# A change to a kernel

A Trainium2 kernel in raw Bass. Each change is traced through the code before it is run; then its result is given, and at the end why.

## The inputs

From the reference program:

~~~python
kernel_name = 'mk_macaron_d4_jaxref_r8_8adc66'
~~~

The reference program's inputs, by name, type and shape:

~~~text
L0_attn_x: float32 [4, 512, 128]
L0_attn_w_qkv: float32 [384, 128]
L0_attn_w_out: float32 [128, 128]
L0_attn_rel_emb: float32 [129, 8]
L0_ffn_input_patterns: float32 [1024, 128]
L0_ffn_process_input_weights: float32 [512, 1024]
L0_ffn_process_values: float32 [512, 64]
L0_ffn_output_input_weights: float32 [1024, 64]
L0_ffn_output_patterns: float32 [1024, 128]
L1_attn_Wq: float32 [128, 128]
L1_attn_Wk: float32 [128, 128]
L1_attn_Wv: float32 [128, 128]
L1_attn_Wo: float32 [128, 128]
L1_attn_Wb: float32 [128, 16]
L1_attn_bb: float32 [16]
L1_ffn_in_proj_w: float32 [384, 128]
L1_ffn_in_proj_b: float32 [384]
L1_ffn_out_proj_w: float32 [128, 128]
L1_ffn_out_proj_b: float32 [128]
L1_ffn_gate_w: float32 [8, 128]
L1_ffn_gate_b: float32 [8]
L1_ffn_expert_w: float32 [8, 128, 128]
L1_ffn_expert_b: float32 [8, 128]
L1_ffn_ln1_w: float32 [128]
L1_ffn_ln1_b: float32 [128]
L1_ffn_ln2_w: float32 [128]
L1_ffn_ln2_b: float32 [128]
L2_attn_Wqkv: float32 [384, 128]
L2_attn_Wout: float32 [128, 128]
L2_ffn_router_w: float32 [128, 8]
L2_ffn_router_b: float32 [8]
L2_ffn_w1: float32 [8, 128, 1024]
L2_ffn_b1: float32 [8, 1024]
L2_ffn_w2: float32 [8, 512, 128]
L2_ffn_b2: float32 [8, 128]
L3_attn_Wq: float32 [128, 128]
L3_attn_bq: float32 [128]
L3_attn_Wk: float32 [128, 128]
L3_attn_bk: float32 [128]
L3_attn_Wv: float32 [128, 128]
L3_attn_bv: float32 [128]
L3_attn_Wo: float32 [128, 128]
L3_attn_bo: float32 [128]
L3_ffn_wqkv: float32 [2, 128, 1536]
L3_ffn_q_scale: float32 [2, 64]
L3_ffn_k_scale: float32 [2, 64]
L3_ffn_wo: float32 [2, 512, 128]
L3_ffn_ln_g: float32 [2, 128]
L3_ffn_ln_b: float32 [2, 128]
L3_ffn_w1: float32 [2, 128, 682]
L3_ffn_b1: float32 [2, 682]
L3_ffn_w2: float32 [2, 341, 128]
L3_ffn_b2: float32 [2, 128]
~~~

## The kernel

This version passes the check below. Parts that the changes do not touch are left out, as marked.

~~~python
from contextlib import ExitStack, contextmanager
import numpy as np
import concourse.bass as bass
from concourse import mybir
F32 = mybir.dt.float32
BF16 = mybir.dt.bfloat16
I32 = mybir.dt.int32
ALU = mybir.AluOpType
ACT = mybir.ActivationFunctionType
AX = mybir.AxisListType
P = 128
B, L, D = 4, 512, 128
NT = L // P
H, HD = 16, 8
NI, NP_, DV = 1024, 512, 64
KI, KP = NI // 8, NP_ // 8
NE = 8
HID2 = 512
NC2 = HID2 // P
DEPTH, LH, LHD, WIN = 2, 8, 64, 64
INNER = LH * LHD
HID3 = int(D * 4 * 2 / 3)
NC3 = -(-HID3 // P)
REL = 32
MAX_REL = 64
RW = 256
NEG = -1e30
EPS = 1e-5
VW = 168
EXPERT = 2 * HID2 + NC2 * D + 2 * NC2 + D
PLACES = 5
PT = 2 * NT
TILES = PT + NE - 1
# ... lines 34 to 40 stand in the diff
     ("l1f_ln1_w", D), ("l1f_ln1_b", D), ("l1f_ln2_w", D), ("l1f_ln2_b", D),
     ("l1a_qkvb", 3 * D + H), ("l1a_out", 4 * D)],
    [("l2f_rw", NE), ("l2a_qkv", 3 * D), ("l2a_out", D)],
    [("l3a_qkv", 3 * D), ("l3a_out", D), ("l3f_qkv", DEPTH * 3 * INNER), ("l3f_wo", DEPTH * 4 * D),
     ("l3f_w1", DEPTH * 2 * HID3), ("l3f_b1", DEPTH * 2 * NC3), ("l3f_w2", DEPTH * NC3 * D),
     ("l3f_lng", DEPTH), ("l3f_lnb", DEPTH)],
]
L0_COLS = NI + 4 * DV + 3 * D + D
STREAM = [("piw_T", 8 * NP_), ("oiw_T", NI), ("op", 8 * D)]
ROWS = [[("l1f_exp_b", NE * D)],
        [("l1f_qkv_b", 3 * D), ("l1f_out_b", D), ("l1f_gate_b", NE), ("l1a_bb", H), ("l2f_rb", NE)],
        [("l3a_qkv_b", 3 * D), ("l3a_out_b", D), ("l3f_b2", DEPTH * D)]]
ROW_COLS = NE * D
def offsets(fields):
    at, out = 0, {}
    for name, n in fields:
        out[name] = (at, n)
        at += n
    return out, at
class Buffers:
    pass
class Count:
    def __init__(self):
        self.n = 0
    def up(self, by=1):
        self.n += by
        return self.n
class Notes:
    def __init__(self, nc):
        self.nc, self.made = nc, []
    def __call__(self, name):
        self.made.append(self.nc.alloc_semaphore(f"{name}_{self.nc.next_id()}"))
        return self.made[-1]
class SetNotes:
    def __init__(self, held):
        self.held, self.n = held, 0
    def __call__(self, name):
        self.n += 1
        return self.held[self.n - 1]
SET = 40
def nothing(eng):
    pass
class Left:
    def __init__(self, kind, done, **parts):
        self.kind, self.done, self.parts = kind, done, parts
    def seen_by(self, kind):
        return self if kind == self.kind else Left(kind, self.done)
    def __call__(self, eng, part):
        self.parts.get(part, self.done)(eng)
class Ends:
    def __init__(self):
        self.pre = self.core = self.post = self.read = nothing
        self.lane, self.left, self.kept = None, Left(None, nothing), {}
class Lane:
# ... lines 95 to 99 left out
        self.note, self.filled, self.taken = notes, notes("filled"), notes("taken")
# ... lines 101 to 108 left out
    after, parts = stream
# ... lines 110 to 120 left out
def started(name, eng, streams):
    steps = [program(stream, name, eng) for stream in streams]
    for step in steps:
        next(step, None)
# ... lines 125 to 164 left out
def fillers(nc, m, bank, n):
    out = m.ps[:, bank, L - FILL:L].rearrange("p (a b) -> p a b", b=P)
    def tensor(pe):
        for _ in range(n):
            yield 0.0
            nc.tensor.matmul(out, m.identb, m.identb.unsqueeze(1).to_broadcast([P, FILL // P, P]), start=True, stop=True)
# ... lines 171 to 194 left out
def add_row_to_all(nc, m, out, name, a=0, b=None):
    i, at, n = m.row_at[name]
    n = (n if b is None else b) - a
    row = m.rowparts[:, at + a:at + a + n].unsqueeze(1).to_broadcast([P, NT, n])
    return nc.tensor.matmul(out.rearrange("p (t n) -> p t n", t=NT), m.three[:, i, :], row, start=False, stop=True,
                            skip_group_check=True)
def bank(m, i, n=512):
    return m.ps[:, i, 0:n]
def heads8(ap):
    return ap.rearrange("p t (h e) -> p t h e", e=HD)
def v_heads(v):
    return v[:, :, 0:9 * H].rearrange("p t (h e) -> p t h e", e=9)
def norm_notes(lane):
    return lane.note("norm_step"), lane.note("pow_done"), lane.note("norm_ready")
def normalize(nc, m, lane, src, dst, ready=None, gain=None, shift=None, out_T=None, col_gain=None, col_shift=None,
              begun=None, again=0, held=None):
    w = lane.w
    norm_step, pow_done, norm_ready = held or norm_notes(lane)
    f = lane.fills(1) if out_T is not None else None
    def vector(dve):
        yield 0.0
        n = Count()
        if begun is not None:
            begun(dve)
        if again > 0:
            n.up(again * (2 * NT + 1))
            dve.wait_ge(norm_ready, again * NT)
        if ready is not None:
            dve.wait_ge(*ready)
        for t in range(NT):
            nc.vector.bn_stats(w.st6[:, t, :], src[:, t, :]).then_inc(norm_step, 1)
            n.up()
        yield 1.0
        dve.wait_ge(norm_step, n.n)
        for t in range(NT):
            nc.vector.bn_aggr(w.mv[:, t, :], w.st6[:, t, :]).then_inc(norm_step, 1)
            n.up()
        yield 1.5
        dve.wait_ge(norm_step, n.n)
        nc.vector.tensor_scalar(w.ve[:, 0:NT], w.mv[:, :, 1], EPS, None, ALU.add).then_inc(norm_step, 1)
        n.up()
        yield 3.5
        dve.wait_ge(pow_done, again + 1)
        for t in range(NT):
            ins = nc.vector.tensor_scalar(dst[:, t, :], src[:, t, :], w.mv[:, t, 0:1], w.rstd[:, t:t + 1],
                                          ALU.subtract, ALU.mult)
            if gain is None:
                ins.then_inc(norm_ready, 1)
            else:
                ins.then_inc(norm_step, 1)
        if gain is not None:
            yield 4.5
            dve.wait_ge(norm_step, n.up(NT))
            nc.vector.tensor_tensor(dst, dst, gain.unsqueeze(1).to_broadcast([P, NT, D]), ALU.mult).then_inc(norm_step, 1)
            yield 5.5
            dve.wait_ge(norm_step, n.up())
            nc.vector.tensor_tensor(dst, dst, shift.unsqueeze(1).to_broadcast([P, NT, D]),
                                    ALU.add).then_inc(norm_ready, NT)
# ... lines 253 to 259 stand in the diff
            pe.wait_ge(lane.taken, f)
        for t in range(NT):
            pe.wait_ge(norm_ready, again * NT + (NT if gain is not None else t + 1))
            ins = nc.tensor.transpose(lane.at[:, t * P:(t + 1) * P], dst[:, t, :], m.weight["ident"])
        ins.then_inc(lane.filled, 1)
    def scalar(act):
        yield 6.0 if gain is None else 8.5
        act.wait_ge(lane.filled, f + 1)
        if col_gain is None:
            nc.scalar.copy(out_T, lane.at).then_inc(lane.taken, 1)
        else:
            nc.scalar.activation(out_T, lane.at, ACT.Identity, bias=col_shift, scale=col_gain).then_inc(lane.taken, 1)
    span = (7.0 if gain is None else 10.0) if out_T is not None else (5.0 if gain is None else 7.0)
    if out_T is None:
        lane.add(span, vector=vector, gpsimd=gpsimd)
    else:
        lane.add(span, vector=vector, gpsimd=gpsimd, tensor=tensor, scalar=scalar)
    return norm_ready
def turn_tok(nc, m, lane, src, out_T, ready):
    f = lane.fills(1)
    def tensor(pe):
        yield 0.0
        pe.wait_ge(*ready)
        if f > 0:
            pe.wait_ge(lane.taken, f)
        for t in range(NT):
            ins = nc.tensor.transpose(lane.at[:, t * P:(t + 1) * P], src[:, t, :], m.weight["ident"])
        ins.then_inc(lane.filled, 1)
    def scalar(act):
        yield 1.5
        act.wait_ge(lane.filled, f + 1)
        nc.scalar.copy(out_T, lane.at).then_inc(lane.taken, 1)
    lane.add(2.5, tensor=tensor, scalar=scalar)
def project_heads(nc, m, lane, a, srcs, row, q_dst, k_dst, V, q_scale, first_use=True):
    free = a.free
    f = lane.fills(NT)
    def tensor(pe):
        for t in range(NT):
            yield 2.0 * t
            if f + t > 0:
                pe.wait_ge(lane.taken, f + t)
            for src_T, weight, s, z in srcs:
                ins = nc.tensor.matmul(lane.at[:, s:z], src_T[:, t * P:(t + 1) * P], weight[:, s:z],
                                       start=s == 0, stop=True, skip_group_check=s > 0)
            if row is not None:
                ins = add_row(nc, m, lane.at[:, 0:srcs[-1][3]], row, 0, srcs[-1][3], skip_group_check=True)
            ins.then_inc(lane.filled, 1)
    def scalar(act):
        for t in range(NT):
            yield 2.0 * t + 1.0
            act.wait_ge(lane.filled, f + t + 1)
            nc.scalar.activation(q_dst[:, t, :], lane.at[:, 0:D], ACT.Copy, scale=q_scale)
            nc.scalar.copy(k_dst[:, t, :], lane.at[:, D:2 * D])
            if t == 0:
# ... lines 314 to 325 left out
def stack_parts(nc, m, lane, a, raw, stkq, stkk, res, ready, first_q=True, first_k=True):
# ... lines 327 to 375 left out
    lane.add(7.5, vector=vector, scalar=scalar, gpsimd=gpsimd)
# ... lines 377 to 398 left out
    lane.add(0.1, gpsimd=gpsimd)
    return (cleared, 1) if first_use else None
def turn_stacks(nc, m, lane, a, stkk, ready, cleared=None, once=False, on_vector=(1, 3, 5, 7)):
# ... lines 402 to 434 left out
    lane.pairs = pairs
    if on_vector:
        lane.add(17.0, tensor=tensor, scalar=scalar, vector=vector)
    else:
        lane.add(17.0, tensor=tensor, scalar=scalar)
    return lane.taken, f + 8
def rope_heads(nc, m, lane, x, o, tmp, groups, interleaved, ready):
    products, turned = lane.note("products"), lane.note("roped")
    full = [P, NT, groups, 4]
    def vector(dve):
        x1, x2 = x[:, :, :, 0:HD:2], x[:, :, :, 1:HD:2]
        c = m.weight["rope_cos"].rearrange("p (t i) -> p t i", t=NT).unsqueeze(2).to_broadcast(full)
        s = m.weight["rope_sin"].rearrange("p (t i) -> p t i", t=NT).unsqueeze(2).to_broadcast(full)
# ... lines 448 to 481 left out
    lane.add(5.0, tensor=tensor, vector=vector)
    return lane.taken, f + 1
def divide(nc, m, lane, otok, ot):
# ... lines 485 to 494 left out
    def vector(dve):
        for t in range(NT):
# ... lines 497 to 500 left out
            nc.vector.reciprocal(inv, o[:, :, HD]).then_inc(inverted, 1)
            dve.wait_ge(inverted, t + 1)
            nc.vector.tensor_tensor(ot[:, t, :].rearrange("p (h e) -> p h e", e=HD), o[:, :, 0:HD],
                                    inv.unsqueeze(2).to_broadcast([P, H, HD]), ALU.mult).then_inc(lane.taken, 1)
    lane.add(8.5, tensor=tensor, vector=vector)
# ... lines 506 to 533 left out
    lane.add(5.0, tensor=tensor, scalar=scalar, vector=vector)
# ... lines 535 to 538 left out
def gates(nc, m, lane, src_T, weight, row, k, keep_probability, sel, again=0, held=None):
    w = lane.w
    f = lane.fills(1)
    exped, gate_step, chosen = held or gate_notes(lane)
    lg = lane.at[:, 0:NT * NE].rearrange("p (t e) -> p t e", t=NT)
    full = [P, NT, NE]
# ... lines 545 to 557 left out
    def vector(dve):
# ... lines 559 to 564 left out
        nc.vector.tensor_tensor(w.gl[:, :, :], lg, w.g4[:, 0:NT].unsqueeze(2).to_broadcast(full),
# ... lines 566 to 570 left out
        nc.vector.reciprocal(w.g4[:, 2 * NT:3 * NT], w.g4[:, NT:2 * NT]).then_inc(gate_step, 1)
        dve.wait_ge(gate_step, n.up())
        nc.vector.tensor_tensor(w.gl[:, :, :], w.gp[:, :, :],
                                w.g4[:, 2 * NT:3 * NT].unsqueeze(2).to_broadcast(full), ALU.mult).then_inc(gate_step, 1)
        yield 4.5
        dve.wait_ge(gate_step, n.up())
        other, own = w.gl[:, :, :].unsqueeze(2).to_broadcast(wide), w.gl[:, :, :].unsqueeze(3).to_broadcast(wide)
# ... lines 578 to 581 left out
        tri8 = m.weight["tri8"].unsqueeze(1).to_broadcast([P, NT, NE * NE])
# ... lines 583 to 597 left out
    lane.add(7.5, tensor=tensor, scalar=scalar, vector=vector)
# ... lines 599 to 635 left out
    normalize(nc, m, lane, m.x[b], s.h, out_T=s.hT)
# ... lines 637 to 681 left out
def l0_ffn_core(nc, m, note, a, b, l, before):
    c, w = m.l0f, m.rank_core
    row_in, row, columns, shifted, exped, proc, agg_in, agg, outs_in = (note(n) for n in (
        "row_in", "row", "columns", "shifted", "exped", "proc", "agg_in", "agg", "outs_in"))
# ... lines 686 to 696 left out
    def tensor(pe):
# ... lines 698 to 711 left out
        for i in range(CP):
            ins = nc.tensor.matmul(m.ps[0:DV, 1, 1:2], m.weight["ones"][:, 0:DV], w.wv[:, i:i + 1],
# ... lines 714 to 724 left out
    def scalar(act):
# ... lines 726 to 730 left out
        act.wait_ge(shifted, 1)
# ... lines 732 to 736 left out
    def vector(dve):
# ... lines 738 to 746 left out
        nc.vector.tensor_reduce(m.nm[:, 0:1], w.row, AX.X, ALU.max, negate=True).then_inc(shifted, 1)
# ... lines 748 to 755 left out
        nc.vector.reciprocal(m.aggv[0:DV, 1:2], m.ps[0:DV, 1, 1:2]).then_inc(agg_step, 1)
# ... lines 757 to 764 left out
def l0_ffn_post(nc, m, lane, a, b, l):
# ... lines 766 to 791 left out
    def vector(dve):
# ... lines 793 to 801 left out
        nc.vector.scalar_tensor_tensor(out=m.x[b], in0=lane.at[:, 0:D].unsqueeze(1).to_broadcast([P, NT, D]), scalar=0.5,
                                       in1=m.x[b], op0=ALU.mult, op1=ALU.add).then_inc(lane.taken, 1)
    lane.add(26.0, tensor=tensor, scalar=scalar, vector=vector)
    return lane.done
FULL, CAUSAL, BLOCK32 = range(3)
def attend8(nc, m, note, a, kind, before):
# ... lines 808 to 852 left out
    def nm_of(unit):
        at, step = unit[0][0] * NT + unit[0][1], NT if len(unit) > 1 and unit[0][1] == unit[1][1] else 1
        return m.nm[:, at:at + (len(unit) - 1) * step + 1:step]
    def tensor(pe):
        def score(i):
# ... lines 858 to 865 left out
            if kind == BLOCK32:
                nc.tensor.matmul(b, m.identb, m.negblock.unsqueeze(1).to_broadcast([P, NT, P]),
# ... lines 868 to 873 left out
            if kind == CAUSAL:
                n = len(unit)
                ins = nc.tensor.matmul(b[:, 0:n * nk].rearrange("p (n k) -> p n k", n=n)[:, :, nk - P:nk], m.identb,
                                       m.negcausal.unsqueeze(1).to_broadcast([P, n, P]), start=False, stop=True,
# ... lines 878 to 890 left out
        def shifted_score(i):
# ... lines 892 to 898 left out
            if kind == BLOCK32:
                nc.tensor.matmul(b, m.negblock, m.identb.unsqueeze(1).to_broadcast([P, NT, P]),
# ... lines 901 to 907 left out
            if kind == CAUSAL:
                n = len(unit)
                ins = nc.tensor.matmul(b[:, 0:n * w].rearrange("p (n k) -> p n k", n=n)[:, :, 0:P], m.negcausal,
                                       m.identb.unsqueeze(1).to_broadcast([P, n, P]), start=False, stop=True,
# ... lines 912 to 1031 left out
    normalize(nc, m, lane, m.x[b], s.h, out_T=s.hT)
# ... lines 1033 to 1074 left out
    lane.add(14.0, tensor=tensor, scalar=scalar, sync=sync, vector=vector)
# ... lines 1076 to 1080 left out
def l0_attn_core(nc, m, note, a, b, l, before):
    units = [(g, half) for g in range(4) for half in range(2)]
# ... lines 1083 to 1087 left out
    scores, added, least, shifted, exps, turned, pT_ready, av, o_out = (note(n) for n in (
        "scores", "added", "least", "shifted", "exps", "turned", "pT_ready", "av", "o_out"))
# ... lines 1090 to 1114 left out
    def tensor(pe):
        def score(i):
            g, half = units[i]
# ... lines 1118 to 1120 left out
            if half == 0:
                nc.tensor.matmul(out[:, 0:BK], m.identb, m.far, start=True, stop=True)
            for n, at, _, _ in blocks(half):
                for j in range(4):
                    q, k = score_rows(a, 4 * g + j)
                    keys = (k[:, 0:BQ].unsqueeze(1).to_broadcast([P, 2, BQ]) if n == 0 else
# ... lines 1127 to 1138 left out
        def weigh(u):
            g, half = units[u]
            pe.wait_ge(pT_ready, u + 1)
            if half == 0 and g >= 1:
                pe.wait_ge(o_out, g)
            for n, at, v, row in blocks(half):
# ... lines 1145 to 1161 left out
    def vector(dve):
        for i in range(U):
            g, half = units[i]
# ... lines 1165 to 1167 left out
            dve.wait_ge(rel_in[2 * (g % NREL) + half], 16 * 4 * (g // NREL + 1))
            if i >= NPR:
                dve.wait_ge(turned, i - NPR + 1)
            nc.vector.tensor_tensor(p, bank(m, S[i % 2]), rel[:, g % NREL, half * L:(half + 1) * L], ALU.add).then_inc(added, 1)
# ... lines 1172 to 1176 left out
            nc.vector.tensor_tensor(eight(p), eight(p), lows(i).unsqueeze(2).to_broadcast([P, 8, BK]),
                                    ALU.subtract).then_inc(shifted, 1)
    def scalar(act):
        for i in range(U + WEIGH + 1):
            if i < U:
                yield i + 1.4
                act.wait_ge(shifted, i + 1)
# ... lines 1184 to 1206 left out
    lane.read = divided
    return lane.done
def l1_ffn_pre(nc, m, lane, a, b, l):
# ... lines 1210 to 1214 left out
    roped = rope_heads(nc, m, lane, heads8(y), heads8(s.h), tmp, H, True, (norm_ready, NT))
    turn_tok(nc, m, lane, y, s.hT2, (norm_ready, NT))
    turn_tok(nc, m, lane, s.h, s.hT, roped)
# ... lines 1218 to 1222 left out
    turn_stacks(nc, m, lane, a, s.stkk, stacked, cleared, on_vector=() if l == 1 and b >= 2 else (1, 3, 5, 7))
# ... lines 1224 to 1226 left out
def l1_ffn_post(nc, m, lane, a, b, l):
# ... lines 1228 to 1230 left out
    lane.read = divided
# ... lines 1232 to 1236 left out
    summed = lane.note("summed")
# ... lines 1238 to 1249 left out
    def vector(dve):
        dve_at = Count()
        for u in range(2 * NT):
# ... lines 1253 to 1258 left out
            for i in range(4):
                e = 4 * e0 + i
                if e > 0:
                    dve.wait_ge(summed, dve_at.n)
# ... lines 1263 to 1265 left out
                if i < 3:
                    ins.then_inc(summed, 1)
# ... lines 1268 to 1281 left out
    lane.add(1.0, vector=vector2)
# ... lines 1283 to 1285 left out
def l1_attn_pre(nc, m, lane, a, b, l):
    free = a.free
    s = m.pre
    normalize(nc, m, lane, m.x[b], s.h, out_T=s.hT)
# ... lines 1290 to 1314 left out
    def vector(dve):
        n = Count()
        norm2, root, part = m.ss[:, 0, :], m.ss[:, 1, :], m.rooting
# ... lines 1318 to 1322 left out
        nc.vector.tensor_tensor(v_heads(a.V)[:, :, :, 0:HD], v.rearrange("p t (h e) -> p t h e", e=HD),
                                m.beta[:, :, :].unsqueeze(3).to_broadcast([P, NT, H, HD]), ALU.mult).then_inc(zeroed, 1)
# ... lines 1325 to 1345 left out
        nc.vector.tensor_tensor(heads8(s.raw), heads8(s.qk),
                                m.ss[:, 1, :].rearrange("p (t h) -> p t h", t=NT).unsqueeze(3).to_broadcast(
                                    [P, NT, 2 * H, HD]), ALU.mult).then_inc(normed, 1)
    lane.add(20.0, tensor=tensor, scalar=scalar, gpsimd=gpsimd, vector=vector)
# ... lines 1350 to 1357 left out
    lane.add(2.0, gpsimd=keep_k)
# ... lines 1359 to 1362 left out
def l1_attn_core(nc, m, note, a, b, l, before):
# ... lines 1364 to 1409 left out
    def vector(dve):
# ... lines 1411 to 1421 left out
        for i in range(U):
# ... lines 1423 to 1426 left out
            nc.vector.tensor_tensor(prob[:, i % 2, :].rearrange("p (b j q) -> p b j q", b=2, j=2),
                                    m.ps[:, 2 * (i % 2):2 * (i % 2) + 2, 0:2 * P].rearrange("p b (j q) -> p b j q", j=2),
                                    m.weight["causalT"].unsqueeze(1).unsqueeze(1).to_broadcast([P, 2, 2, P]),
# ... lines 1430 to 1441 left out
    lane.read = project_turned(nc, m, lane, a.otok, m.weight["l1a_out"], m.x[b])
    return lane.done
def l2_ffn_pre(nc, m, lane, a, b, l):
# ... lines 1445 to 1448 left out
    for i in range(2):
        normalize(nc, m, lane, m.x[b + i], s.both[i], out_T=s.hT, begun=lane.x_ready(b + i), again=i, held=norms)
        chosen = gates(nc, m, lane, s.hT, m.weight["l2f_rw"], "l2f_rb", 1, False, sel[:, i * NT:(i + 1) * NT, :],
                       again=i, held=routes)
    groups = [range(i, min(i + 4, TILES)) for i in range(0, TILES, 4)]
    f = lane.fills(1 + len(groups))
    step, placed, sorted_in = (lane.note(n) for n in ("step", "placed", "sorted_in"))
# ... lines 1456 to 1458 left out
    def tensor(pe):
# ... lines 1460 to 1462 left out
        for t in range(PT):
            nc.tensor.matmul(ranks[:, t, :], m.causalb, sel[:, t, :], start=(t == 0), stop=True, skip_group_check=True)
            ins = nc.tensor.matmul(counts[:, t + 1:PT + 1, :], m.onesb, sel[:, t, :].unsqueeze(1).to_broadcast([P, PT - t, NE]),
# ... lines 1466 to 1475 left out
    def vector(dve):
# ... lines 1477 to 1480 left out
        nc.vector.tensor_tensor(q.over, totals.unsqueeze(2).to_broadcast([P, NE, PT]),
                                m.weight["fills"].unsqueeze(1).to_broadcast([P, NE, PT]), ALU.is_gt).then_inc(step, 1)
        dve.wait_ge(step, n.up())
        nc.vector.tensor_reduce(q.tiles, q.over, AX.X, ALU.add).then_inc(step, 1)
        yield 3.3
        dve.wait_ge(step, n.up())
        nc.vector.tensor_tensor(q.earlier, q.tiles.unsqueeze(1).to_broadcast([P, NE, NE]),
                                m.weight["tri8"].rearrange("p (a b) -> p a b", a=NE), ALU.mult).then_inc(step, 1)
        dve.wait_ge(step, n.up())
        nc.vector.tensor_reduce(q.first, q.earlier, AX.X, ALU.add).then_inc(step, 1)
        yield 4.1
        dve.wait_ge(step, n.up())
        nc.vector.tensor_scalar(q.start, q.first, float(P), -1.0, ALU.mult, ALU.add).then_inc(step, 1)
        nc.vector.tensor_tensor(q.begun, q.first[:, 1:NE].unsqueeze(1).to_broadcast([P, TILES, NE - 1]),
                                m.weight["tiles"].unsqueeze(2).to_broadcast([P, TILES, NE - 1]), ALU.is_le).then_inc(step, 1)
        dve.wait_ge(step, n.up(2))
        nc.vector.tensor_tensor(q.row, ranks, q.start.unsqueeze(1).to_broadcast([P, PT, NE]), ALU.add).then_inc(lane.taken, 1)
        nc.vector.tensor_reduce(q.expert, q.begun, AX.X, ALU.add).then_inc(step, 1)
        yield 5.0
        dve.wait_ge(lane.taken, f + 1)
        nc.vector.tensor_tensor(q.row, q.row, sel, ALU.mult).then_inc(step, 1)
        dve.wait_ge(step, n.up(2))
        nc.vector.tensor_reduce(q.at, q.row, AX.X, ALU.add).then_inc(step, 1)
        nc.vector.tensor_scalar(m.expert_of[b // 2], q.expert, float(P), None, ALU.mult)
        dve.wait_ge(step, n.up())
# ... lines 1506 to 1528 left out
    lane.placed, lane.tiles = places_known, tiles
    lane.add(26.0, tensor=tensor, vector=vector, gpsimd=gpsimd, sync=sync, scalar=scalar)
# ... lines 1531 to 1663 left out
    lane.add(14.0, gpsimd=gpsimd, vector=vector)
# ... lines 1665 to 1668 left out
    lane.kept = {b: kept(0), b + 1: kept(1)}
    return kept(1)
def rope_attn_pre(nc, m, lane, a, b, weight, row, interleaved, once):
    s = m.pre
    cleared = None if once else clear_q(nc, m, lane, a, b < 2)
    normalize(nc, m, lane, m.x[b], s.h, out_T=s.hT, begun=lane.x_ready(b))
    ready = project_heads(nc, m, lane, a, [(s.hT, weight, 0, 3 * D)], row, s.qk[:, :, 0:D], s.qk[:, :, D:2 * D], a.V,
                          HD ** -0.5, b < 2)
    tmp = [s.tmp[:, i, :].rearrange("p (t h e) -> p t h e", t=NT, e=4) for i in range(4)]
    roped = rope_heads(nc, m, lane, heads8(s.qk), heads8(s.raw), tmp, 2 * H, interleaved, ready)
    stacked = stack_parts(nc, m, lane, a, s.raw_heads, a.stkq, s.stkk, s.res, roped, b < 2, b == 0)
    turn_stacks(nc, m, lane, a, s.stkk, stacked, cleared, once)
    return lane.done
def l2_attn_pre(nc, m, lane, a, b, l):
    return rope_attn_pre(nc, m, lane, a, b, m.weight["l2a_qkv"], None, False, False)
def l2_attn_core(nc, m, note, a, b, l, before):
    return attend8(nc, m, note, a, BLOCK32, before)
def l2_attn_post(nc, m, lane, a, b, l):
    divided = divide(nc, m, lane, a.otok, m.post.ot)
    out_project(nc, m, lane, m.post.ot, m.post.oT, m.weight["l2a_out"], None, m.x[b], m.x[b], divided)
    lane.read = divided
    return lane.done
def l3_attn_pre(nc, m, lane, a, b, l):
    return rope_attn_pre(nc, m, lane, a, b, m.weight["l3a_qkv"], "l3a_qkv_b", True, True)
def l3_attn_core(nc, m, note, a, b, l, before):
    return attend8(nc, m, note, a, FULL, before)
def l3_attn_post(nc, m, lane, a, b, l):
    divided = divide(nc, m, lane, a.otok, m.post.ot)
    out_project(nc, m, lane, m.post.ot, m.post.oT, m.weight["l3a_out"], "l3a_out_b", m.x[b], m.x[b], divided)
    lane.read = divided
    return lane.done
def l3_layer_pre(nc, m, lane, a, b, l):
    free = a.free
    s = m.pre
    y = m.y[b]
    half = D // 2
    if l == 0:
        norm_ready = normalize(nc, m, lane, m.x[b], y, begun=lane.x_ready(b))
    f0 = lane.fills(1)
    banks = (lane.at, bank(m, 5)) if lane.spare else (lane.at,)
    N = len(banks)
    first_set, none_set = lane.note("first_set"), lane.note("none_set")
    def turn_pe(pe):
        yield 0.0
        for t in range(NT):
            if l == 0:
                pe.wait_ge(norm_ready, t + 1)
            ins = nc.tensor.transpose(lane.at[:, t * P:(t + 1) * P], y[:, t, :], m.weight["ident"])
        ins.then_inc(lane.filled, 1)
    def turn_act(act):
        yield 1.5
        act.wait_ge(lane.filled, f0 + 1)
        nc.scalar.copy(s.hT[0:half, :], lane.at[0:half, :])
        nc.scalar.copy(s.hT[half:D, 1:L], lane.at[half:D, 0:L - 1]).then_inc(lane.taken, 1)
    def turn_dve(dve):
        yield 0.0
        nc.vector.memset(s.hT[half:D, 0:1], 0.0).then_inc(first_set, 1)
        free(dve)
        nc.vector.memset(a.V3s[0:64, 0, :], 0.0).then_inc(none_set, 1)
    lane.add(3.0, tensor=turn_pe, scalar=turn_act, vector=turn_dve)
    qkv = m.weight["l3f_qkv"].rearrange("p (l s n) -> p l s n", l=DEPTH, s=3)
    cs, sn = m.rotary["cos"][:, l], m.rotary["sin"][:, l]
# ... lines 1731 to 1738 stand in the diff
    def fill_of(t, i):
        if i < 3:
            return f + (3 * t if t <= 1 else 6 + 5 * (t - 2) + 2) + i
        return f + (5 * t + 6 if t < NT - 1 else 5 * NT - 2) + i - 3
    def tensor(pe):
        def project(t, i):
            at = fill_of(t, i)
            if t == 0 and i == 0:
                pe.wait_ge(first_set, 1)
                if b == 0:
                    pe.wait_ge(m.l3_loaded, 16)
                if N == 2:
                    free(pe)
            pe.wait_ge(lane.taken, max(at - N + 1, f))
            nc.tensor.matmul(banks[at % N], s.hT[:, t * P:(t + 1) * P], qkv[:, l, i, :], start=True, stop=True).then_inc(lane.filled, 1)
        def turn(t, i):
            at = fill_of(t, i)
            pe.wait_ge(roped, t + 1)
            pe.wait_ge(lane.taken, at - N + 1)
            for c in range(4):
                ins = nc.tensor.transpose(banks[at % N][:, c * P:(c + 1) * P],
                                          s.qt[:, t % 2, ((i - 3) * 4 + c) * P:((i - 3) * 4 + c + 1) * P], m.weight["ident"])
            ins.then_inc(lane.filled, 1)
        for t in range(NT + 1):
            if t >= 2:
                for i in (3, 4):
                    yield T * t - 2.5 + 1.5 * (i - 3)
                    turn(t - 2, i)
            if t < NT:
                for i in range(3):
                    yield T * t + 1.7 * i
                    project(t, i)
        for i in (3, 4):
            yield T * (NT + 1) - 4.0 + 1.5 * (i - 3)
            turn(NT - 1, i)
    def scalar(act):
        for t in range(NT + 1):
            if t >= 2:
                for i in (3, 4):
                    yield T * t - 1.8 + 1.5 * (i - 3)
                    take_turn(act, t - 2, i)
            if t < NT:
                for i in range(3):
                    yield T * t + 1.7 * i + 0.8
                    act.wait_ge(lane.filled, fill_of(t, i) + 1)
                    src = banks[fill_of(t, i) % N]
                    if i == 2:
                        if t == 0:
                            free(act)
                        nc.scalar.copy(a.V3[:, t, :], src).then_inc(lane.taken, 1)
                    else:
                        if i == 0 and t >= 2:
                            act.wait_ge(cosed, t - 1)
                            act.wait_ge(sined, t - 1)
                        nc.scalar.copy(s.raw3[:, t % 2, i * INNER:(i + 1) * INNER], src).then_inc(copied, 1)
                        if i == 0 and t >= 1:
                            act.wait_ge(summed, t)
                        nc.scalar.activation(s.sq[:, i * INNER:(i + 1) * INNER], src, ACT.Square).then_inc(lane.taken, 1)
        for i in (3, 4):
            yield T * (NT + 1) - 3.3 + 1.5 * (i - 3)
            take_turn(act, NT - 1, i)
    def take_turn(act, t, i):
        act.wait_ge(lane.filled, fill_of(t, i) + 1)
        src = banks[fill_of(t, i) % N].rearrange("p (c q) -> p c q", c=4)
        nc.scalar.copy((a.Q3 if i == 3 else a.K3)[:, :, t * P:(t + 1) * P], src).then_inc(lane.taken, 1)
    def sync(sp):
        yield T * NT
        sp.wait_ge(lane.taken, fill_of(NT - 1, 2) + 1)
        sp.dma_start(a.V3s[64:128, :, :], a.V3[0:64, :, :]).then_inc(shifted, 16)
        sp.dma_start(a.V3s[0:64, 1:NT, :], a.V3[64:128, 0:NT - 1, :]).then_inc(shifted, 16)
    def gpsimd(pool):
        for t in range(NT):
            x, o = heads(s.raw3[:, t % 2, :]), heads(s.rot)
            for i, (z, y0) in enumerate(((0, hl), (hl, 0))):
                yield T * t + 4.0 + 1.5 * i
# ... lines 1814 to 1826 stand in the diff
            yield T * t + 4.5
            dve.wait_ge(copied, 2 * t + 2)
            if t >= 2:
                dve.wait_ge(lane.filled, fill_of(t - 2, 4) + 1)
            nc.vector.tensor_tensor(heads(s.qt[:, t % 2, :]), heads(s.raw3[:, t % 2, :]),
                                    cs[:, t, :, :].unsqueeze(2).to_broadcast(full), ALU.mult).then_inc(cosed, 1)
            yield T * t + 5.5
            dve.wait_ge(lane.taken, fill_of(t, 1) + 1)
            if t >= 1:
# ... lines 1836 to 1853 stand in the diff
        eng.wait_ge(lane.taken, lane.n)
        eng.wait_ge(shifted, 32)
        eng.wait_ge(none_set, 1)
    return done
def l3_layer_core(nc, m, note, a, b, l, before):
    BL = L // WIN
    units = [(c, half) for c in range(4) for half in range(2)]
    U = len(units)
    NP3, NT3 = 3, 3
    TURN, WEIGH = 2, 3
    S, PT, O = (0, 1), (2, 3), 4
    scores, negmax, exps, inverted, scaled, turned, pT_ready, av, o_out = (note(n) for n in (
        "scores", "negmax", "exps", "inverted", "scaled", "turned", "pT_ready", "av", "o_out"))
    left, ready = before.left.seen_by("l3_layer"), before.lane
    prob = m.core[:, 0:NP3 * L].rearrange("p (s n) -> p s n", s=NP3)
    pT = m.core[:, NP3 * L:(NP3 + NT3) * L].rearrange("p (s n) -> p s n", s=NT3)
    def blocks(ap):
        return ap.rearrange("p (n k) -> p n k", n=4)
    def keys(n):
        return WIN * (n - 1)
    def value(n, c, e):
        v = a.V3 if n % 2 else a.V3s
        return v[:, n // 2, LHD * (2 * c + e):LHD * (2 * c + e + 1)]
    def tensor(pe):
        for i in range(U + WEIGH):
            yield i
            if i < U:
                c, half = units[i]
                out = bank(m, S[i % 2])
                if i == 0:
                    ready.done(pe)
                    left(pe, "score banks")
                if i >= 2:
                    pe.wait_ge(exps, 4 * (i - 1))
                heads = [slice(64 * e, 64 * e + 64) for e in range(2)]
                if half == 0:
                    for rows in heads:
                        nc.tensor.matmul(out[rows, 0:P], m.identb[rows, rows], m.negfirst[rows, :], start=True, stop=True)
                    for rows in heads:
                        nc.tensor.matmul(blocks(out)[rows, 1:4, :], m.identb[rows, rows],
                                         m.negwin[rows, :].unsqueeze(1).to_broadcast([64, 3, P]),
                                         start=False, stop=True, skip_group_check=True)
                else:
                    for rows in heads:
                        nc.tensor.matmul(blocks(out)[rows], m.identb[rows, rows],
                                         m.negwin[rows, :].unsqueeze(1).to_broadcast([64, 4, P]), start=True, stop=True)
                for r in range(4):
                    n = 4 * half + r
                    lo, at = (0, WIN) if n == 0 else (keys(n), 0)
                    for e in range(2):
                        rows = slice(64 * e, 64 * e + 64)
                        ins = nc.tensor.matmul(out[rows, r * P + at:(r + 1) * P], a.Q3[rows, c, n * WIN:(n + 1) * WIN],
                                               a.K3[rows, c, lo:(n + 1) * WIN], start=False, stop=True, skip_group_check=True)
                ins.then_inc(scores, 1)
# ... lines 1908 to 1918 left out
            if i >= WEIGH:
                u = i - WEIGH
                c, half = units[u]
# ... lines 1922 to 1925 left out
                if half == 0 and c >= 1:
                    pe.wait_ge(o_out, c)
                for r in range(4):
                    n = 4 * half + r
# ... lines 1930 to 1954 left out
    def vector(dve):
        for i in range(U + WEIGH):
# ... lines 1957 to 1961 left out
            if 1 <= i <= U:
                u = i - 1
                dve.wait_ge(exps, 4 * i)
                nc.vector.reciprocal(m.rsum[:, 4 * u:4 * u + 4], m.sums[:, 4 * u:4 * u + 4]).then_inc(inverted, 1)
                dve.wait_ge(inverted, i)
                p = blocks(prob[:, u % NP3, :])
                nc.vector.tensor_tensor(p, p, m.rsum[:, 4 * u:4 * u + 4].unsqueeze(2).to_broadcast([P, 4, P]),
                                        ALU.mult).then_inc(scaled, 1)
            if i >= WEIGH:
                u = i - WEIGH
                c, half = units[u]
                if half == 1:
# ... lines 1974 to 1991 left out
def l3_layer_post(nc, m, lane, a, b, l):
    s = m.post
    y = m.y[b]
    half = D // 2
    lane.read = added = project_turned(nc, m, lane, a.otok, m.weight["l3f_wo"][:, l * 4 * D:(l + 1) * 4 * D], y)
    moved, first_set, copied = lane.note("moved"), lane.note("first_set"), lane.note("half_copied")
    def shift_sync(sp):
        yield 0.0
        sp.wait_ge(*added)
        sp.dma_start(s.h[1:113, :, half:D], y[0:112, :, half:D]).then_inc(moved, 16)
        sp.dma_start(s.h[113:P, :, half:D], y[112:P - 1, :, half:D]).then_inc(moved, 16)
        sp.dma_start(s.h[0:1, 1:NT, half:D], y[P - 1:P, 0:NT - 1, half:D]).then_inc(moved, 16)
    def shift_dve(dve):
        yield 0.5
        nc.vector.memset(s.h[0:1, 0, half:D], 0.0).then_inc(first_set, 1)
        dve.wait_ge(*added)
        nc.vector.tensor_copy(s.h[:, :, 0:half], y[:, :, 0:half]).then_inc(copied, 1)
# ... lines 2009 to 2011 left out
    lane.add(9.0, sync=shift_sync, vector=shift_dve)
    normalize(nc, m, lane, s.h, s.h, ready=(copied, 1), out_T=s.hT, col_gain=m.weight["l3f_lng"][:, l:l + 1],
# ... lines 2014 to 2365 left out
def macaron(nc, packs, experts, stream, rel_emb, rows, masks, rope3, qk_scale, x_in, out):
    ctx = ExitStack()
    with ctx:
# ... lines 2369 to 2375 left out
        m.weight, m.row_at, m.rotary = {}, {}, {}
# ... lines 2377 to 2455 left out
        for i in range(2):
            w = Buffers()
            w.st6, w.mv, w.ve, w.rstd = sb(f"st6_{i}", NT, 6), sb(f"mv_{i}", NT, 2), sb(f"ve_{i}", NT), sb(f"rstd_{i}", NT)
# ... lines 2459 to 2465 left out
        m.ss, m.beta = sb("ss", 2, NT * 2 * H), sb("beta", NT, H)
# ... lines 2467 to 2470 left out
        m.rotary["cos"], m.rotary["sin"] = sb("cos3", DEPTH, NT, 2, LHD), sb("sin3", DEPTH, NT, 2, LHD)
# ... lines 2472 to 2487 left out
        m.sorted_in = nc.dram_tensor("sorted_in", [TILES * P, D], F32).ap()
# ... lines 2489 to 2499 left out
        row_in, rope_in, emb_in = (ctx.enter_context(nc.semaphore(n)) for n in ("row_in", "rope_in", "emb_in"))
        mk = m.core[:, 0:5 * P]
        rt = pre[:, 0:2 * NT * 2 * LHD].rearrange("p (a t s e) -> p a t s e", a=2, t=NT, s=2)
        qs = pre[:, 1024:1024 + DEPTH * 2 * LHD].rearrange("p (l s e) -> p l s e", l=DEPTH, s=2)
# ... lines 2504 to 2507 left out
        with nc.Block() as block:
# ... lines 2509 to 2517 left out
            def _(act):
# ... lines 2519 to 2521 left out
                act.dma_start(qs.rearrange("p l s e -> p (l s e)"),
                              qk_scale.to_broadcast([P, DEPTH * 2 * LHD])).then_inc(rope_in, 16)
# ... lines 2524 to 2588 left out
        def make_tables(notes):
# ... lines 2590 to 2594 left out
            def vector(dve):
# ... lines 2596 to 2614 left out
                hl = LHD // 2
                for l in range(DEPTH):
                    yield 0.4 + 0.2 * l
                    nc.vector.tensor_tensor(m.rotary["cos"][:, l], rt[:, 0],
                                            qs[:, l].unsqueeze(1).to_broadcast([P, NT, 2, LHD]), ALU.mult)
                    for a, b in ((0, hl), (hl, 0)):
                        yield 0.5 + 0.2 * l
                        nc.vector.tensor_tensor(m.rotary["sin"][:, l, :, :, a:a + hl], rt[:, 1, :, :, a:a + hl],
                                                qs[:, l, :, b:b + hl].unsqueeze(1).to_broadcast([P, NT, 2, hl]),
# ... lines 2624 to 2636 left out
        def streams_of(k, notes, before, ends):
# ... lines 2638 to 2709 left out
            if first + 2 <= k < len(units):
                def keep(pool):
# ... lines 2712 to 2717 left out
                    held = sets[(k + 1) % 3]
                    pool.sem_clear(range(held[0].num, held[-1].num + 1))
                    pool.sem_inc(cleared, 1)
                streams.append((nothing, [(1.0, dict(gpsimd=keep))]))
            streams = [(after, parts) for after, parts in streams if parts]
            bank = FILL_AT.get(names[units[k][0]]) if 0 <= k < len(units) else 2
            if k == len(units) - 1:
                bank = 6
            if k >= 1 and lane.spare:
                bank = None
            if bank is not None and k != 1:
                order = ORDERS[SLOT_ORDERS[k]].get("tensor", "") if k in SLOT_ORDERS else ""
                n = sum(c for i, c in runs(order) if i == len(streams))
                streams.append((before.pre if k == len(units) - 1 else before.core, fillers(nc, m, bank, n)))
            return streams
        for k in range(-1, first):
            notes = Notes(nc)
            slot(nc, notes, streams_of(k, notes, Ends(), Ends()), ORDERS[SLOT_ORDERS[k]] if k in SLOT_ORDERS else {})
        sets = [[nc.alloc_semaphore(f"set{i}_{n}") for n in range(SET)] for i in range(3)]
        cleared, opened = (ctx.enter_context(nc.semaphore(n)) for n in ("cleared", "opened"))
        passed = {e: ctx.enter_context(nc.semaphore(f"passed_{e}")) for e in ("tensor", "vector", "scalar", "gpsimd", "sync")}
        slots, before = [], Ends()
        for k in range(first, len(units) + 1):
            ends = Ends()
            slots.append((k, streams_of(k, SetNotes(sets[k % 3]), before, ends)))
            before = ends
        def all_slots(name, eng):
            ahead = None
            for k, streams in slots:
                def gate(eng, early=True):
                    if first + 2 <= k < len(units):
                        eng.wait_ge(cleared, k - first - 1)
                        if early:
                            eng.sem_inc(opened, 1)
                ahead = merge(name, eng, streams, ORDERS[SLOT_ORDERS[k]] if k in SLOT_ORDERS else {}, ahead,
                              slots[k - first + 1][1] if k < len(units) else None, gate)
                if ahead is None:
                    gate(eng, False)
                eng.sem_inc(passed[name], 1)
        with nc.Block() as block:
            @block.tensor
            def _(pe):
                all_slots("tensor", pe)
            @block.vector
            def _(dve):
                all_slots("vector", dve)
            @block.scalar
            def _(act):
                all_slots("scalar", act)
            @block.gpsimd
            def _(pool):
                all_slots("gpsimd", pool)
            @block.sync
            def _(sp):
                all_slots("sync", sp)
def shape_constants():
    i = np.arange(P)
    f = np.float32
# ... lines 2776 to 2782 stand in the diff
    inv = (f(1.0) / f(10000.0) ** (np.arange(0, HD, 2, dtype=f) / f(HD))).astype(f)
    ang = (pos[:, None] * inv[None, :]).astype(f).astype(np.float64)
    for name, fn in (("rope_cos", np.cos), ("rope_sin", np.sin)):
        c[name] = fn(ang).astype(f).reshape(NT, P, 4).transpose(1, 0, 2).reshape(P, NT * 4)
    q, k = i[:, None], i[None, :]
    causal = np.where(k <= q, 0, NEG)
    block32 = np.where((k <= q) & (k // 32 == q // 32), 0, NEG)
    q64 = q % WIN
    window = np.where((k >= q64) & (k <= q64 + WIN), 0, NEG)
    first = np.where((k >= WIN) & (k <= q64 + WIN), 0, NEG)
    masks = np.concatenate([np.eye(P), causal, block32, window, first], 1).astype(f)
    half = np.arange(0, LHD, 2, dtype=f)
    inv = (f(1.0) / f(10000.0) ** (half / f(LHD))).astype(f)
    ang = (pos[:, None] * inv[None, :]).astype(f).astype(np.float64)
    base = ((half + f(0.4 * LHD)) / f(1.4 * LHD)).astype(f)
    power = ((pos - L // 2) / f(WIN // 2)).astype(f)
    scale = (base[None, :].astype(np.float64) ** power[:, None]).astype(f).astype(np.float64)
    tabs = []
    for fn, first in ((np.cos, 1.0), (np.sin, -1.0)):
        v = fn(ang).astype(f).astype(np.float64)
        t = np.stack([np.concatenate([first * v * s, v * s], 1) for s in (8.0 * scale, 1.0 / scale)], 1)
        tabs.append(t.reshape(NT, P, 2, LHD).transpose(1, 0, 2, 3))
    rope3 = np.stack(tabs, 1).astype(f).reshape(P, -1)
    return c, masks, rope3
def lay_out(g, c):
    def tiles(a, n):
        return a.reshape(n, P, -1).transpose(1, 0, 2).reshape(P, -1)
    def on_128(a):
        out = np.zeros((P, a.shape[1]), a.dtype)
        out[:a.shape[0]] = a
        return out
    def on_heads(a):
        out = np.zeros((4, 4, 32, a.shape[1]), a.dtype)
        out[:, :, :HD] = a.reshape(4, 4, HD, -1)
        return out.transpose(1, 2, 0, 3).reshape(P, -1)
    d = dict(c)
    d["ip_T"] = g["L0_ffn_input_patterns"].T
    d["piw_T"] = tiles(g["L0_ffn_process_input_weights"].T, 8)
    d["pv"] = tiles(g["L0_ffn_process_values"], 4)
    d["oiw_T"] = on_128(g["L0_ffn_output_input_weights"].T)
    d["op"] = tiles(g["L0_ffn_output_patterns"], 8)
    d["l0_qkv"], d["l0_out"] = g["L0_attn_w_qkv"].T, g["L0_attn_w_out"].T
    d["l1f_qkv"], d["l1f_out"], d["l1f_gate"] = g["L1_ffn_in_proj_w"].T, g["L1_ffn_out_proj_w"].T, g["L1_ffn_gate_w"].T
    d["l1f_exp"] = g["L1_ffn_expert_w"].transpose(2, 0, 1).reshape(D, -1)
    for n in ("ln1_w", "ln1_b", "ln2_w", "ln2_b"):
        d["l1f_" + n] = np.broadcast_to(g["L1_ffn_" + n][None, :], (P, D))
    d["l1a_qkvb"] = np.concatenate([g["L1_attn_" + n] for n in ("Wq", "Wk", "Wv", "Wb")], 1)
    d["l1a_out"] = on_heads(g["L1_attn_Wo"])
    d["l2f_rw"] = g["L2_ffn_router_w"]
    b1 = g["L2_ffn_b1"].reshape(NE, 2 * NC2, P).transpose(0, 2, 1)
    b2 = np.broadcast_to(g["L2_ffn_b2"][:, None, :], (NE, P, D))
    w2 = g["L2_ffn_w2"].reshape(NE, NC2, P, D).transpose(0, 2, 1, 3).reshape(NE, P, -1)
    experts = np.concatenate([g["L2_ffn_w1"], w2, b1, b2], 2).reshape(NE * P, EXPERT)
    d["l2a_qkv"], d["l2a_out"] = g["L2_attn_Wqkv"].T, g["L2_attn_Wout"].T
    d["l3a_qkv"] = np.concatenate([g["L3_attn_" + n].T for n in ("Wq", "Wk", "Wv")], 1)
# ... lines 2838 to 2841 left out
    b1 = np.zeros((DEPTH, 2, NC3 * P), np.float32)
    b1[:, :, :HID3] = g["L3_ffn_b1"].reshape(DEPTH, 2, HID3)
    d["l3f_b1"] = b1.reshape(DEPTH, 2, NC3, P).transpose(3, 0, 1, 2).reshape(P, -1)
    w2 = np.zeros((DEPTH, NC3 * P, D), np.float32)
# ... lines 2846 to 2848 left out
    packs = [np.concatenate([d[n] for n, _ in fields], 1) for fields in LEVELS]
    r = {"l1f_qkv_b": g["L1_ffn_in_proj_b"], "l1f_out_b": g["L1_ffn_out_proj_b"],
         "l1f_gate_b": g["L1_ffn_gate_b"], "l1f_exp_b": g["L1_ffn_expert_b"], "l1a_bb": g["L1_attn_bb"],
         "l2f_rb": g["L2_ffn_router_b"],
         "l3a_qkv_b": np.concatenate([g["L3_attn_" + n] for n in ("bq", "bk", "bv")]), "l3a_out_b": g["L3_attn_bo"],
         "l3f_b2": g["L3_ffn_b2"]}
    rows = np.zeros((len(ROWS), ROW_COLS), np.float32)
# ... lines 2856 to 2858 left out
    stream = np.concatenate([d[n] for n, _ in STREAM], 1)
    qk_scale = np.stack([g["L3_ffn_q_scale"], g["L3_ffn_k_scale"]], 1).reshape(1, -1)
    return packs, experts, stream, rows, qk_scale
def kernel(**inputs):
    import concourse.bacc as bacc
    from concourse.bass_utils import run_bass_kernel_spmd
    g = {k: np.asarray(v) for k, v in inputs.items()}
# ... lines 2866 to 2869 left out
    arrays = {k: np.ascontiguousarray(v) for k, v in arrays.items()}
# ... lines 2871 to 2879 left out
~~~

## The check

Each version is built for the chip and then run in the instruction-level simulator with its race detector on. The run must end, and the outputs must be finite and agree with the reference within bounds. A version can fail by a data race, a semaphore race, a deadlock, NaN or inf, wrong values, a read of memory that it has not written, or a refusal by the build. The simulator fills memory that was never written with NaN and refuses most reads of bytes that still belong to an earlier tile.

## Change 1, to the kernel above

~~~diff
--- before.py
+++ after.py
@@ -34,7 +34,7 @@
 SCRATCH = 4096
 LEVELS = [
     [("ident", P), ("tri", P), ("causalT", P), ("blockdiag", P), ("tri8", NE * NE), ("rope_cos", NT * 4),
-     ("rope_sin", NT * 4), ("neg_half", NT), ("half", NT * 32), ("ones", P),
+     ("rope_sin", NT * 4), ("neg_half", NT * 8), ("ones", P),
      ("fills", PT), ("tiles", TILES)],
     [("ip_T", NI), ("pv", 4 * DV), ("l0_qkv", 3 * D), ("l0_out", D),
      ("l1f_qkv", 3 * D), ("l1f_out", D), ("l1f_gate", NE), ("l1f_exp", NE * D),
@@ -253,7 +253,7 @@
     def gpsimd(pool):
         yield 2.0
         pool.wait_ge(norm_step, (again + 1) * (2 * NT + 1))
-        nc.gpsimd.tensor_tensor(w.rstd[:, 0:NT], w.ve[:, 0:NT], m.weight["neg_half"], ALU.pow).then_inc(pow_done, 1)
+        nc.gpsimd.tensor_tensor(w.rstd[:, 0:NT], w.ve[:, 0:NT], m.weight["neg_half"][:, 0:NT], ALU.pow).then_inc(pow_done, 1)
     def tensor(pe):
         yield 4.5 if gain is None else 7.0
         if f > 0:
@@ -1731,8 +1731,8 @@
     hl = LHD // 2
     full = [P, 2, LH, LHD]
     f = lane.fills(5 * NT)
-    copied, shifted, summed, rooted, step, cosed, sined, roped = (lane.note(n) for n in (
-        "copied", "shifted", "summed", "rooted", "step", "cosed", "sined", "roped"))
+    copied, shifted, summed, held, rooted, step, cosed, sined, roped = (lane.note(n) for n in (
+        "copied", "shifted", "summed", "held", "rooted", "step", "cosed", "sined", "roped"))
     T = 9.0
     def heads(ap):
         return ap.rearrange("p (s h e) -> p s h e", s=2, e=LHD)
@@ -1814,13 +1814,15 @@
                 if i == 0:
                     pool.wait_ge(copied, 2 * t + 2)
                     if t >= 1:
-                        pool.wait_ge(step, 3 * t)
+                        pool.wait_ge(step, t)
                 ins = nc.gpsimd.tensor_tensor(o[:, :, :, z:z + hl], x[:, :, :, y0:y0 + hl],
                                               sn[:, t, :, z:z + hl].unsqueeze(2).to_broadcast([P, 2, LH, hl]), ALU.mult)
             ins.then_inc(sined, 1)
             yield T * t + 7.0
-            pool.wait_ge(summed, t + 1)
-            nc.gpsimd.tensor_tensor(m.ss[:, 1, 0:2 * LH], m.ss[:, 0, 0:2 * LH], m.weight["half"][:, 0:2 * LH],
+            pool.wait_ge(held, t + 1)
+            if t >= 1:
+                pool.wait_ge(roped, t)
+            nc.gpsimd.tensor_tensor(m.ss[:, 1, 0:2 * LH], m.ss[:, 0, 64:64 + 2 * LH], m.weight["neg_half"][:, 0:2 * LH],
                                     ALU.pow).then_inc(rooted, 1)
     def vector(dve):
         for t in range(NT):
@@ -1836,18 +1838,17 @@
                 dve.wait_ge(rooted, t)
             nc.vector.tensor_reduce(m.ss[:, 0, 0:2 * LH], s.sq.rearrange("p (h e) -> p h e", e=LHD),
                                     AX.X, ALU.add).then_inc(summed, 1)
+            dve.wait_ge(summed, t + 1)
+            nc.vector.tensor_scalar(m.ss[:, 0, 64:64 + 2 * LH], m.ss[:, 0, 0:2 * LH], 1e-24, None, ALU.max).then_inc(held, 1)
             yield T * t + 8.0
             dve.wait_ge(sined, t + 1)
             dve.wait_ge(cosed, t + 1)
             nc.vector.tensor_tensor(s.qt[:, t % 2, :], s.qt[:, t % 2, :], s.rot, ALU.add).then_inc(step, 1)
             yield T * t + 10.0
             dve.wait_ge(rooted, t + 1)
-            nc.vector.tensor_scalar(m.ss[:, 0, 64:64 + 2 * LH], m.ss[:, 1, 0:2 * LH], 1e-12, None, ALU.max).then_inc(step, 1)
-            dve.wait_ge(step, 3 * t + 2)
-            nc.vector.reciprocal(m.ss[:, 1, 64:64 + 2 * LH], m.ss[:, 0, 64:64 + 2 * LH]).then_inc(step, 1)
-            dve.wait_ge(step, 3 * t + 3)
+            dve.wait_ge(step, t + 1)
             q = s.qt[:, t % 2, :].rearrange("p (h e) -> p h e", e=LHD)
-            nc.vector.tensor_tensor(q, q, m.ss[:, 1, 64:64 + 2 * LH].unsqueeze(2).to_broadcast([P, 2 * LH, LHD]),
+            nc.vector.tensor_tensor(q, q, m.ss[:, 1, 0:2 * LH].unsqueeze(2).to_broadcast([P, 2 * LH, LHD]),
                                     ALU.mult).then_inc(roped, 1)
     lane.add(T * (NT + 1), tensor=tensor, scalar=scalar, gpsimd=gpsimd, vector=vector, sync=sync)
     def done(eng):
@@ -2776,7 +2777,7 @@
     c = {"ident": np.eye(P, dtype=f), "tri": (i[None, :] < i[:, None]).astype(f),
          "causalT": (i[:, None] <= i[None, :]).astype(f), "blockdiag": (i[:, None] // HD == i[None, :] // HD).astype(f),
          "tri8": np.broadcast_to(np.tril(np.ones((NE, NE), f), -1).reshape(1, -1), (P, NE * NE)),
-         "neg_half": np.full((P, NT), -0.5, f), "half": np.full((P, NT * 32), 0.5, f), "ones": np.ones((P, P), f),
+         "neg_half": np.full((P, NT * 8), -0.5, f), "ones": np.ones((P, P), f),
          "fills": np.broadcast_to(P * np.arange(PT, dtype=f), (P, PT)),
          "tiles": np.broadcast_to(np.arange(TILES, dtype=f), (P, TILES))}
     pos = np.arange(L, dtype=f)
~~~

### Trace

1. The hunks in order.
 - `LEVELS[0]`: `neg_half` goes from NT = 4 to NT*8 = 32 columns; `half` (NT*32 = 128 columns) is gone. The pack shrinks by 28 - 128 = -100 columns, and `ones`, `fills`, `tiles` move.
 - `normalize`: the GpSimd pow reads `neg_half[:, 0:NT]`.
 - `l3_layer_pre` notes: a ninth name, `held`, is inserted.
 - GpSimd: `pool.wait_ge(step, 3 * t)` becomes `step, t`; the pow now waits `held, t+1` and, for t >= 1, `roped, t`; it reads `m.ss[:, 0, 64:80]` with exponent -0.5 and writes `m.ss[:, 1, 0:16]`.
 - Vector: after the reduce a max with 1e-24 is added; the later max and reciprocal go; the last multiply reads `m.ss[:, 1, 0:16]` after `step, t+1`.
 - `shape_constants`: the arrays follow the new widths.

2. Pack layout. Does any width disagree? `np.full((P, NT * 8), -0.5, f)` gives 32 columns and the field says NT * 8 = 32. `half` leaves both the field list and the dict. `lay_out` concatenates `d[n] for n, _ in fields`, so data and list move together. `ones` starts 100 columns earlier in both. Closed.

3. Shapes of the new reads. In `normalize`, `w.rstd[:, 0:NT]` and `w.ve[:, 0:NT]` have 4 columns, and the exponent slice has 4. In the l3 pow, out is 1,0:16, in is 0,64:80, and the exponent is `neg_half[:, 0:16]`, inside 32. `m.ss` is `sb("ss", 2, NT * 2 * H)`, rows of 128, so 64:80 fits. All lie in SBUF, legal for GpSimd. The pow op on GpSimd with `neg_half` is the same operation as in `normalize`, but with 16 columns.

4. Does another reader still name `half`, or use `neg_half` whole? The printed lines hold local variables named `half`, but no other `m.weight["half"]`. The body of `l1_attn_pre` between its `norm2, root, part` line and the final multiply is left out, and so are other parts. A width of 128 is exactly NT * 2 * H, so an unseen reader there can be imagined; no printed line shows one. Not decided, and not counted as a finding.

5. Note count. `SetNotes` indexes a held list of SET = 40. For l == 0 the pre takes visible names: `filled`, `taken` (2), norm (3), `first_set`, `none_set` (2), and now 9, so 16 instead of 15. `l3_layer_core` takes 9, making 25 if paired. The post shows `moved`, `first_set`, `half_copied` (3), a normalize (3) and its own lane's 2, making 33 before the unseen part. The l3 post's remaining notes are left out, so the total cannot be formed. A 41st note would be an index error at build; the printed lines do not show it. The rest is untested risk.

6. Semaphore values on Vector and GpSimd, t = 0. The reduce writes `ss[0,0:16]` and raises `summed` to 1; Vector waits `summed >= 1`, so the tensor_scalar reads landed sums. The wait is needed: the Trainium skill (VectorE page) says the drain does not make same-engine read-after-write safe. It raises `held` to 1. GpSimd waits `held >= 1`, reads 64:80, writes row 1 0:16, raises `rooted` to 1. Vector's add waits `sined` 1 and `cosed` 1, raises `step` to 1. The multiply waits `rooted` 1 and `step` 1, so both operands are complete, and raises `roped` to 1.

7. t = 1. GpSimd sin products wait `step >= 1`: is `s.rot` free? Its reader is the add of t = 0, which is precisely the instruction that makes `step` 1. The old code had three increments per trip, so 3t matched then and t matches now. The Vector reduce waits `rooted >= 1`. The new max then overwrites 64:80; its earlier reader, pow 0, completed with `rooted` 1. The reduce overwrites 0:16; its earlier reader, max 0, completed with `held` 1, which pow 0 waited on. Closed by `dve.wait_ge(rooted, t)`.

8. Write-after-read on `ss[1,0:16]`. The reader is now the big multiply rather than the small max. Pow 1 waits `roped >= 1`, raised by the multiply of t = 0. For t = 3: `held` 4, `roped` 3, then `rooted` 4, `step` 4, `roped` 4. Final values: `held` 4, `step` 4, `roped` 4, `rooted` 4. Each has one incrementing instruction per trip on one engine, so no wait can be met by a different increment. The PE's `roped, t + 1` keeps its meaning.

9. Pow 0 of the following unit has no `roped` wait. Could it overwrite row 1 while multiply 3 of the previous unit still reads? Its `held` 1 follows the reduce of that unit, which waits `lane.taken` for projection fill 1. That comes from a ScalarE evacuation, itself after a PE matmul. The previous unit's PE stream waited `roped >= 4` in `turn(NT - 1, i)`. The previous unit's `done` also demands `lane.taken >= lane.n`, which needs those turns. Provided the new pre follows the old one on the PE, which the shared `lane.at` demands, the chain orders them. The stream gate itself is partly left out.

10. Does the new `roped` wait close a cycle? Multiply t-1 stands before reduce t and max t in the Vector generator, so `held` t+1 already needs multiply t-1 issued. Multiply t-1 needs only `rooted` t and `step` t, from pow t-1 and add t-1. Sin products t wait `step` t, also earlier. The number of yields per generator is unchanged (4 per trip on Vector, 3 on GpSimd), so recorded `ORDERS` runs still match, and the new waits sit inside existing steps. Nothing waits forward.

11. Clearing of sets. Every increment of each note must be ordered before `sem_clear`. `held` 4 is waited by GpSimd at t = 3, `step` 4 by Vector, `roped` 4 by the PE. `summed` 4 is now waited by Vector rather than GpSimd, so it is still observed.

12. Values. The old form was 1 / max(sqrt(x), 1e-12). The new one is max(x, 1e-24)^-0.5: for x >= 1e-24 it is x^-0.5, and below it is 1e12, the same limit. 1e-24 is a normal fp32 number, so the base is never 0 and no infinity arises. The per-head factor is used as a multiplier in both. `sq` is refilled by ScalarE only after `summed, t`, unchanged.

13. Weighing. The riskiest new access is the pow's write to `ss[1,0:16]` against the broadcast multiply, closed by `pool.wait_ge(roped, t)` inside a unit and by the PE's `roped` wait across units. The counts, shapes and numerics agree. What remains is an unseen reader of `half` and the limit of 40 notes, neither shown by a printed line. The forecast is that this version passes.

Verdict before the run: it passes the check (chance of passing: 84 in 100).

### Result

The version passed the check.

## Why change 1 passed

A near version deadlocked:

~~~text
DeadlockException: Deadlock detected!
simulate(): machine quiescent with 5 timeline(s) still parked — deadlock:
  Core 0: DVE is stuck at I-30028 (EventSemaphore, just before kernel.py:1851): set1_21 (Sem173) is 2 and must be >= 3. PL I-41641 (TensorTensor, kernel.py:1825) would add 1, but comes 1 instruction after I-41640, where PL is stuck; 40 more instructions would add to it.
  Core 0: ACT is stuck at I-36965 (EventSemaphore, just before kernel.py:1608): set1_0 (Sem152) is 12 and must be >= 13. PE I-16404 (Matmult, kernel.py:1593) would add 1, but comes 13 instructions after I-16389, where PE is stuck; 171 more instructions would add to it.
[cut]
~~~

From that version to this one:

~~~diff
--- before.py
+++ after.py
@@ -1732,6 +1732,6 @@
     full = [P, 2, LH, LHD]
     f = lane.fills(5 * NT)
-    copied, shifted, summed, rooted, step, cosed, sined, roped = (lane.note(n) for n in (
-        "copied", "shifted", "summed", "rooted", "step", "cosed", "sined", "roped"))
+    copied, shifted, summed, held, rooted, step, cosed, sined, roped = (lane.note(n) for n in (
+        "copied", "shifted", "summed", "held", "rooted", "step", "cosed", "sined", "roped"))
     T = 9.0
     def heads(ap):
@@ -1815,10 +1815,10 @@
                     pool.wait_ge(copied, 2 * t + 2)
                     if t >= 1:
-                        pool.wait_ge(step, 2 * t)
+                        pool.wait_ge(step, t)
                 ins = nc.gpsimd.tensor_tensor(o[:, :, :, z:z + hl], x[:, :, :, y0:y0 + hl],
                                               sn[:, t, :, z:z + hl].unsqueeze(2).to_broadcast([P, 2, LH, hl]), ALU.mult)
             ins.then_inc(sined, 1)
             yield T * t + 7.0
-            pool.wait_ge(step, 3 * t + 1)
+            pool.wait_ge(held, t + 1)
             if t >= 1:
                 pool.wait_ge(roped, t)
@@ -1840,5 +1840,5 @@
                                     AX.X, ALU.add).then_inc(summed, 1)
             dve.wait_ge(summed, t + 1)
-            nc.vector.tensor_scalar(m.ss[:, 0, 64:64 + 2 * LH], m.ss[:, 0, 0:2 * LH], 1e-24, None, ALU.max).then_inc(step, 1)
+            nc.vector.tensor_scalar(m.ss[:, 0, 64:64 + 2 * LH], m.ss[:, 0, 0:2 * LH], 1e-24, None, ALU.max).then_inc(held, 1)
             yield T * t + 8.0
             dve.wait_ge(sined, t + 1)
@@ -1847,5 +1847,5 @@
             yield T * t + 10.0
             dve.wait_ge(rooted, t + 1)
-            dve.wait_ge(step, 2 * t + 2)
+            dve.wait_ge(step, t + 1)
             q = s.qt[:, t % 2, :].rearrange("p (h e) -> p h e", e=LHD)
             nc.vector.tensor_tensor(q, q, m.ss[:, 1, 0:2 * LH].unsqueeze(2).to_broadcast([P, 2 * LH, LHD]),
~~~

The easiest place to break is the pow's wait for the max. One `step` raised by both max and add would serve with the pow's wait at `2 * t + 1`, since Vector issues max t before add t: the pow of trip t must run before the multiply of t, while the add of t may come either side of the pow. Here `held` counts only the max and `step` only the add. `pool.wait_ge(held, t + 1)` therefore needs only max t, which already lies behind multiply t-1.

The near version raised `step` twice per trip, by max and add, yet the pow waited `step, 3 * t + 1`, a count left from three increments. Trip 0 needs 1 and max 0 gives it. Trip 1 needs 4, reached by add 1. Trip 2 needs 7, but max 2 and add 2 bring only 6, and max 3 lies behind multiply 2, which waits `rooted` 3 from that same pow.

The message fits: DVE stands at a semaphore that "is 2 and must be >= 3", and the PL TensorTensor that would add 1 comes 1 instruction after where PL is stuck. The message names the semaphore only as `set1_21`, but by the hunk's line numbers kernel.py:1825 is the pow, whose increment is `rooted`, and kernel.py:1851 is the multiply that waits for it. The ACT and PE entries likely follow from it.

The rule comes from the code's own counts: a wait must not exceed the increments reachable before it.

The buffer reuse is covered by `pool.wait_ge(roped, t)` for the multiply's read of row 1, and `dve.wait_ge(rooted, t)` for the pow's read of 64:80.

On a chip. No chip run of this version is shown, and a pass in the simulator leaves that open.

The trace in hindsight. The forecast was right. Steps 6, 8 and 10 decided it: one incrementing instruction per note, final values 4, and no wait that needs a later instruction. Step 4 left open an unseen reader of `half`, and step 5 a 41st note against `SET = 40`; the pass settles both for this build. Step 9 leaned on a stream gate partly left out and on the shared `lane.at`, and step 10 on recorded orders that are not printed. The pass shows no race across units in the simulator, but not which line orders them.

To carry over. When increments are added to or removed from a counted semaphore in a loop, recompute every wait on it for trips 0, 1 and 2, and check that the value is reachable without an instruction that itself waits on the waiter; a wrong slope can pass the first trips.
